# Block kernel: quantised activations transposed by SP-queue DMA instead of TensorE, with the SP program laid out by attention slot

A Trainium2 kernel in raw Bass, reviewed for correctness before it was run.

## The reference

~~~python
import numpy as np
import jax
import jax.numpy as jnp
def _softmax(x, axis=-1):
    return jax.nn.softmax(x, axis=axis)
def _gelu(x):
    return jax.nn.gelu(x, approximate=True)
def _silu(x):
    return jax.nn.silu(x)
def _sigmoid(x):
    return jax.nn.sigmoid(x)
def _layernorm(x, axis=-1, eps=1e-05):
    m = jnp.mean(x, axis=axis, keepdims=True)
    v = jnp.var(x, axis=axis, keepdims=True)
    return (x - m) / jnp.sqrt(v + eps)
def _scatter_add(tgt, idx, src, axis=0):
    return tgt.at[idx].add(src)
def _segment_sum(src, seg, n):
    return jax.ops.segment_sum(src, seg, n)
kernel_name = 'mk_seq_preln_d1_jaxref_r4_848234'
def setup_inputs(seed: int=0):
    np.random.seed(seed)
    _w = jnp.asarray
    def _L0_attn_setup():
        import jax, jax.numpy as jnp
        import numpy as np
        N_EMBD = 256
        N_HEAD = 16
        HEAD_DIM = N_EMBD // N_HEAD
        LATENT_DIM = N_EMBD // 2
        B, T = (4, 512)
        key = jax.random.key(seed)
        ks = jax.random.split(key, 5)
        def init(k, fan_in, fan_out):
            bound = 1.0 / np.sqrt(fan_in)
            return jax.random.uniform(k, (fan_in, fan_out), jnp.float32, -bound, bound)
        return {'x': jax.random.normal(ks[0], (B, T, N_EMBD), jnp.float32), 'Wc_down': init(ks[1], N_EMBD, LATENT_DIM), 'Wq_up': init(ks[2], LATENT_DIM, N_EMBD), 'Wkv_up': init(ks[3], LATENT_DIM, 2 * HEAD_DIM), 'Wc_proj': init(ks[4], N_EMBD, N_EMBD)}
    _L0_attn_in = _L0_attn_setup()
    def _L0_ffn_setup():
        import jax, jax.numpy as jnp
        import numpy as np
        B, S, N_EMBD = (4, 1024, 256)
        HIDDEN = 4 * N_EMBD
        M_BITS_FC = 3
        M_BITS_PROJ = 3
        BLOCK_K = 32
        def block_quant(v, m_bits, bk):
            *lead, K = v.shape
            vb = v.reshape(*lead, K // bk, bk)
            amax = jnp.max(jnp.abs(vb), axis=-1, keepdims=True)
            tiny = jnp.asarray(2.0 ** (-126), v.dtype)
            e = jnp.floor(jnp.log2(jnp.maximum(amax, tiny)))
            scale = jnp.exp2(e - m_bits)
            q = jnp.round(vb / scale) * scale
            q = vb + jax.lax.stop_gradient(q - vb)
            return q.reshape(v.shape)
        def lowprec_linear(x, w, b, m_bits, bk):
            xq = block_quant(x, m_bits, bk)
            wq = block_quant(w, m_bits, bk)
            return jnp.einsum('bsk,nk->bsn', xq, wq) + b
        key = jax.random.key(seed)
        k0, k1, k2 = jax.random.split(key, 3)
        x = jax.random.normal(k0, (B, S, N_EMBD), jnp.float32)
        w_fc = jax.random.normal(k1, (HIDDEN, N_EMBD), jnp.float32) * (1.0 / np.sqrt(N_EMBD))
        b_fc = jnp.zeros((HIDDEN,), jnp.float32)
        w_proj = jax.random.normal(k2, (N_EMBD, HIDDEN), jnp.float32) * (1.0 / np.sqrt(HIDDEN))
        b_proj = jnp.zeros((N_EMBD,), jnp.float32)
        return {'x': x, 'w_fc': w_fc, 'b_fc': b_fc, 'w_proj': w_proj, 'b_proj': b_proj}
    _L0_ffn_in = _L0_ffn_setup()
    _d = {'L0_attn_x': _L0_attn_in['x'], 'L0_attn_Wc_down': _L0_attn_in['Wc_down'], 'L0_attn_Wq_up': _L0_attn_in['Wq_up'], 'L0_attn_Wkv_up': _L0_attn_in['Wkv_up'], 'L0_attn_Wc_proj': _L0_attn_in['Wc_proj'], 'L0_ffn_w_fc': _L0_ffn_in['w_fc'], 'L0_ffn_b_fc': _L0_ffn_in['b_fc'], 'L0_ffn_w_proj': _L0_ffn_in['w_proj'], 'L0_ffn_b_proj': _L0_ffn_in['b_proj']}
    _x0 = _d['L0_attn_x']
    _d['L0_attn_x'] = jax.random.normal(jax.random.fold_in(jax.random.key(seed), 1), (8, 1024, 256), dtype=_x0.dtype)
    del _x0
    return _d
def reference(L0_attn_x, L0_attn_Wc_down, L0_attn_Wq_up, L0_attn_Wkv_up, L0_attn_Wc_proj, L0_ffn_w_fc, L0_ffn_b_fc, L0_ffn_w_proj, L0_ffn_b_proj):
    def _L0_attn_ref(x, Wc_down, Wq_up, Wkv_up, Wc_proj):
        import jax, jax.numpy as jnp
        import numpy as np
        N_EMBD = 256
        N_HEAD = 16
        HEAD_DIM = N_EMBD // N_HEAD
        LATENT_DIM = N_EMBD // 2
        B, T = (4, 512)
        Bsz, Tlen, C = x.shape
        latent = x @ Wc_down
        q = (latent @ Wq_up).reshape(Bsz, Tlen, N_HEAD, HEAD_DIM)
        kv = latent @ Wkv_up
        k, v = (kv[..., :HEAD_DIM], kv[..., HEAD_DIM:])
        scale = 1.0 / np.sqrt(HEAD_DIM)
        att = jnp.einsum('bthd,bsd->bhts', q, k) * scale
        causal = jnp.tril(jnp.ones((Tlen, Tlen), dtype=bool))
        att = jnp.where(causal[None, None], att, -jnp.inf)
        att = jax.nn.softmax(att, axis=-1)
        y = jnp.einsum('bhts,bsd->bthd', att, v).reshape(Bsz, Tlen, C)
        return y @ Wc_proj
    def _L0_ffn_ref(x, w_fc, b_fc, w_proj, b_proj):
        import jax, jax.numpy as jnp
        import numpy as np
        B, S, N_EMBD = (4, 1024, 256)
        HIDDEN = 4 * N_EMBD
        M_BITS_FC = 3
        M_BITS_PROJ = 3
        BLOCK_K = 32
        def block_quant(v, m_bits, bk):
            *lead, K = v.shape
            vb = v.reshape(*lead, K // bk, bk)
            amax = jnp.max(jnp.abs(vb), axis=-1, keepdims=True)
            tiny = jnp.asarray(2.0 ** (-126), v.dtype)
            e = jnp.floor(jnp.log2(jnp.maximum(amax, tiny)))
            scale = jnp.exp2(e - m_bits)
            q = jnp.round(vb / scale) * scale
            q = vb + jax.lax.stop_gradient(q - vb)
            return q.reshape(v.shape)
        def lowprec_linear(x, w, b, m_bits, bk):
            xq = block_quant(x, m_bits, bk)
            wq = block_quant(w, m_bits, bk)
            return jnp.einsum('bsk,nk->bsn', xq, wq) + b
        h = lowprec_linear(x, w_fc, b_fc, M_BITS_FC, BLOCK_K)
        h = jax.nn.gelu(h, approximate=False)
        return lowprec_linear(h, w_proj, b_proj, M_BITS_PROJ, BLOCK_K)
    x = L0_attn_x
    x = x + _L0_attn_ref(_layernorm(x, axis=-1), L0_attn_Wc_down, L0_attn_Wq_up, L0_attn_Wkv_up, L0_attn_Wc_proj)
    x = x + _L0_ffn_ref(_layernorm(x, axis=-1), L0_ffn_w_fc, L0_ffn_b_fc, L0_ffn_w_proj, L0_ffn_b_proj)
    return x
_drawn_inputs = setup_inputs
def setup_inputs(seed=0):
    import zlib
    import numpy as np
    out = dict(_drawn_inputs(seed))
    spreads = {'L0_ffn_b_fc': (0.0, 0.1), 'L0_ffn_b_proj': (0.0, 0.1)}
    factors = {}
    for name, (base, spread) in spreads.items():
        noise = np.random.default_rng([zlib.crc32(name.encode()), seed]).standard_normal(out[name].shape)
        drawn = base * np.exp(spread * noise) if base else spread * noise
        out[name] = jnp.asarray(drawn.astype(out[name].dtype))
    for name, factor in factors.items():
        out[name] = (out[name] * factor).astype(out[name].dtype)
    return out
~~~

## The kernel before

This version passed the check below.

Parts that the change does not touch are left out, as marked.

~~~python
from contextlib import ExitStack
import concourse.bass as bass
from concourse import mybir
F32 = mybir.dt.float32
BF16 = mybir.dt.bfloat16
I32 = mybir.dt.int32
ALU = mybir.AluOpType
ACT = mybir.ActivationFunctionType
AX = mybir.AxisListType
P = 128
B, T, C = 8, 1024, 256
H, D = 16, 16
F = 1024
NT = T // P
CHUNK = 512
NCH = T // CHUNK
KC = C // P
KF = F // P
BLK = 32
MBITS = 3
GROUP = 4
NG = H // GROUP
SCALE = 1.0 / float(D) ** 0.5
EPS = 1e-5
SAFE_SCORE = 80.0
SAFE_PRODUCT = 0.95 * SAFE_SCORE / (D * SCALE)
PAIRS = [(0, 0), (0, 1), (1, 0), (0, 2), (1, 1), (2, 0)]
NP_ = len(PAIRS)
MAXROW = NP_ * D
KROWS = MAXROW + 3
PART3 = 2 * D
EXP_MASK = 0x7F800000
HALF_BIT = 0x00400000
ROUND = float(2 ** (23 - MBITS))
P_SLOTS = 5
FREE = 1
LAG = 3
def attention_tiles():
    tiles, units = [], []
    for g in range(NG):
        for c in range(NCH):
            for kb in range((c + 1) * CHUNK // P):
                q0 = max(kb * P, c * CHUNK)
                w = (c + 1) * CHUNK - q0
                per = 2 if w > 256 else 4
                for h0 in range(0, GROUP, per):
                    tiles.append(dict(g=g, c=c, kb=kb, heads=list(range(h0, h0 + per)), q0=q0, w=w,
                                      step=512 if w > 256 else w, diag=kb * P >= c * CHUNK, unit=len(units)))
                units.append(dict(g=g, c=c, kb=kb, first=kb == 0, last=kb == (c + 1) * CHUNK // P - 1,
                                  tiles=[n for n, t in enumerate(tiles) if t["unit"] == len(units)]))
    return tiles, units
TILES, UNITS = attention_tiles()
NTILE, NUNIT = len(TILES), len(UNITS)
DIAGS = [n for n, t in enumerate(TILES) if t["diag"]]
NYACC = NG * NCH
PV_AT = [u["tiles"][-1] + LAG for u in UNITS]
Y_AT = [PV_AT[n] for n, u in enumerate(UNITS) if u["last"]]
PROJECT = [("T", 0, 0), ("T", 0, 1), ("LAT", 0), ("Q", 0, 0), ("Q", 0, 1), ("K", 0), ("V", 0),
           ("T", 1, 0), ("T", 1, 1), ("LAT", 1), ("Q", 1, 0), ("Q", 1, 1), ("K", 1), ("V", 1), ("FLAG",)]
PROJECT_AT = dict(zip(PROJECT, [11, 12, 13, 18, 21, 25, 28, 33, 35, 37, 40, 43, 47, 50, 54]))
FEED = [("PROJ", t) for t in range(NT // 2)] + [("XT", u) for u in range(2)]
FEED += [x for j in range(NT) for x in (("HT", j), ("F2", j))]
HIDDEN_AT = [31 + 41 * j // (NT - 1) for j in range(NT)]
FEED_AT = dict(zip(FEED, [14, 15, 16, 17, 25, 28] + [x for j in HIDDEN_AT for x in (j + 4, j + 7)]))
FFN1_AT = 30
QUANT_X_AT = [22, 24]
QUANT_H_AT = HIDDEN_AT
LN1_AT = [3, 4, 5, 6]
RSTD1_AT, NORM1_AT = 7, [9, 10]
AMAX_AT = 52
FLAG_LOAD_AT = NTILE - 5
RSTD2_AT, NORM2_AT = 18, [20, 21]
RECIP_AT = [Y_AT[3] + 5, Y_AT[7] + 5]
SCALE_AT = [Y_AT[3] + 11, Y_AT[7] + 11]
WEIGHT_QUANT_AT = [9, 12]
WEIGHTS = [(w, i) for w in ("fc", "proj") for i in range(2)]
WEIGHTS_AT = dict(zip(WEIGHTS, [18, 21, 24, 27]))
N_PROJECT, N_FEED = len(PROJECT), len(FEED)
def ring(attend, feed):
    return [x for n in range(NTILE) for x in [("S", n)] * attend + [("G", j) for j in range(NT) if n == FFN1_AT] * feed]
def at(table, slot):
    return [k for k, v in table.items() if v == slot]
def wait(eng, sem, value):
    if isinstance(value, int) and value <= 0:
        return
    eng.wait_ge(sem, value)
def hold(eng, sem, tick, value):
    wait(eng, sem, value)
    eng.sem_inc(tick, 1)
def block_kernel(nc, x, wc_down, wq_up, wkv_up, wc_proj, w_fc, b_fc, w_proj, b_proj, out):
    ctx = ExitStack()
    with ctx:
        def sb(name, shape, dt):
            return ctx.enter_context(nc.sbuf_tensor(name, shape, dt))
        def psum(name, shape, dt=F32):
            return ctx.enter_context(nc.psum_tensor(name, shape, dt))
        def sem(name):
            return ctx.enter_context(nc.semaphore(name))
        ident_f = sb("ident_f", [P, P], F32)
        ident_b = sb("ident_b", [P, P], BF16)
        future = sb("future", [P, P], F32)
        neg_half = sb("neg_half", [P, NT], F32)
# ... lines 103 to 114 left out
        rstd = sb("rstd", [P, NT], F32)
        xn_t = sb("xn_t", [P, KC, CHUNK], F32)
        lat_t = sb("lat_t", [P, CHUNK], F32)
        qs = sb("qs", [P, KC, 3, T], BF16)
        q_rest = sb("q_rest", [P, KC, CHUNK], F32)
        ks = sb("ks", [D, 3, T], BF16)
        k_rest = sb("k_rest", [D, CHUNK], F32)
        k_next = sb("k_next", [MAXROW, T], BF16)
        v_next = sb("v_next", [P, NT, D], F32)
        amax_q = sb("amax_q", [P, KC * NCH], F32)
        amax_k = sb("amax_k", [D, NCH], F32)
        amax = sb("amax", [P, 2], F32)
        bound = sb("bound", [1, 4], F32)
        safe = sb("safe", [1, 1], I32)
        q_rows = sb("q_rows", [MAXROW + D, H, T], BF16)
        k_rows = sb("k_rows", [KROWS, T], BF16)
        v_ones = sb("v_ones", [P, NT, 2 * D], F32)
        probs = sb("probs", [P, P_SLOTS, 2 * CHUNK], F32)
        y_raw = sb("y_raw", [P, 2, T], F32)
        y_t = sb("y_t", [P, KC, T], F32)
        den = sb("den", [P, KC, T], F32)
        den_dense = sb("den_dense", [P, KC, 8 * T // P], F32)
        x1 = sb("x1", [P, NT, C], F32)
        stats2 = sb("stats2", [P, NT, 6], F32)
        mv2 = sb("mv2", [P, NT, 2], F32)
        rstd2 = sb("rstd2", [P, NT], F32)
        xn2 = sb("xn2", [P, NT, C], F32)
        xq = sb("xq", [P, NT, C], BF16)
        xq_t = sb("xq_t", [P, KC, T], BF16)
        x_exp = sb("x_exp", [P, 2, T // BLK], F32)
        h = sb("h", [P, NT, F], F32)
        hq = sb("hq", [P, 2, F], BF16)
        hq_t = sb("hq_t", [P, 2, KF, P], BF16)
        h_exp = sb("h_exp", [P, 2, F // BLK], F32)
        s_copy = xn_t[:, :, :].rearrange("p k t -> p (k t)")
        neg_max = sb("neg_max", [P, NT, H], F32)
        nm_rest = sb("nm_rest", [P, NT, H], F32)
        nm_parts = sb("nm_parts", [P, NT, 3, H], BF16)
        nm_t = sb("nm_t", [3 * H, T], BF16)
        score = psum("score", [P, 2, 2 * CHUNK])
        yacc = psum("yacc", [P, 2, CHUNK])
        pj = psum("pj", [P, CHUNK])
        fd = psum("fd", [P, CHUNK])
        fd_b = fd[:, :].bitcast(BF16)
        score_b = [score[:, s, :].bitcast(BF16) for s in range(2)]
        w_in = sem("w_in"); ffw_in = sem("ffw_in"); bias_in = sem("bias_in"); bias3_in = sem("bias3_in")
        pool_const = sem("pool_const"); const_ready = sem("const_ready"); ones_ready = sem("ones_ready")
        wquant = sem("wquant"); w_tr = sem("w_tr"); w_ready = sem("w_ready"); bias_split = sem("bias_split")
        x_in = sem("x_in"); ln1_stats = sem("ln1_stats"); ln1_mv = sem("ln1_mv"); ln1_rstd = sem("ln1_rstd")
        xn_done = sem("xn_done"); pj_mm = sem("pj_mm"); pj_read = sem("pj_read"); q_hi = sem("q_hi"); q_lo = sem("q_lo")
        k_hi = sem("k_hi"); k_lo = sem("k_lo"); k_in = sem("k_in"); q_out = [sem(f"q_out{m}") for m in range(KC)]; q_in = [sem(f"q_in{m}") for m in range(KC)]; zeros_out = sem("zeros_out")
        amax_parts = sem("amax_parts"); amax_done = sem("amax_done"); flag_done = sem("flag_done")
        k_ready = sem("k_ready"); v_ready = sem("v_ready")
        s_mm = sem("s_mm"); exp_done = sem("exp_done"); mask_done = sem("mask_done"); pv_done = sem("pv_done")
        y_read = sem("y_read"); y_out = [sem(f"y_out{i}") for i in range(2)]; y_in = sem("y_in")
        den_in = sem("den_in"); rden_out = sem("rden_out")
        recip_done = sem("recip_done"); yn_done = sem("yn_done")
        x1_in = sem("x1_in"); fd_mm = sem("fd_mm"); fd_read = sem("fd_read"); ln2_stats = sem("ln2_stats")
        ln2_mv = sem("ln2_mv"); ln2_rstd = sem("ln2_rstd"); xn2_done = sem("xn2_done"); xq_done = sem("xq_done")
        ffn1_mm = sem("ffn1_mm"); gelu_done = sem("gelu_done"); hq_done = sem("hq_done"); out_done = sem("out_done")
        rm_mm = sem("rm_mm"); rm_read = sem("rm_read"); rm_max = sem("rm_max"); rm_split = sem("rm_split")
        rm_tr = sem("rm_tr"); rm_rows = sem("rm_rows"); rm_in = sem("rm_in")
        pool_tick = sem("pool_tick"); dve_tick = sem("dve_tick"); sp_tick = sem("sp_tick"); pe_tick = sem("pe_tick")
        NRM = NT * H
        RM_IN = 3 * H * 16
        Q_IN = NP_ * 16
        K_IN = NP_ * 16
        x_v = x.rearrange("b (j p) c -> b p j c", p=P)
        out_v = out.rearrange("b (j p) c -> b p j c", p=P)
        q_dram = nc.dram_tensor("q_dram", (H, PART3, 3, T), BF16, kind="Internal").ap()
        y_dram = nc.dram_tensor("y_dram", (H, 2 * D, T), F32, kind="Internal").ap()
        rden_dram = nc.dram_tensor("rden_dram", (H, T), F32, kind="Internal").ap()
        w_fc_raw = h[:, 0:2, :].rearrange("p a (t k) -> p (a t) k", k=C)
        w_proj_raw = h[:, 2:4, :]
        w_fc_q = xq[:, :, :].rearrange("p j c -> p (j c)")
        w_proj_q = hq[:, :, :].rearrange("p a f -> p (a f)")
        bias_row = xn2[0:1, :, :].rearrange("p k t -> p (k t)")[:, 0:F + C]
        bias_parts = x1[0:1, :, :].rearrange("p k t -> p (k t)").bitcast(BF16)[:, 0:3 * (F + C)].rearrange(
            "p (s n) -> p s n", s=3)
        w_exp = [x_exp[:, :, :].rearrange("p a n -> p (a n)"), h_exp[:, :, :].rearrange("p a n -> p (a n)")]
# ... lines 195 to 211 left out
        def _(sp):
            sp.sem_inc(out_done, FREE)
            sp.dma_start(xa[:, :, :], x_v[0]).then_inc(x_in, 16)
            sp.dma_start(wd[:, :, :], wc_down.rearrange("(k p) n -> p k n", p=P)).then_inc(w_in, 16)
            sp.dma_start(wq[:, :], wq_up).then_inc(w_in, 16)
# ... lines 217 to 223 left out
            sp.dma_start(q_dram[:, D:PART3, 2, :].rearrange("h d t -> d h t"),
                         zero_rows[:, :].unsqueeze(1).broadcast_to([D, H, T])).then_inc(zeros_out, 16)
            def heads(m):
                return slice(8 * m, 8 * m + 8)
            def store_queries(c, m):
                hold(sp, q_lo, sp_tick, c * 4 + 2 + m + 1)
                wait(sp, q_in[m], c * Q_IN)
                sp.dma_start(q_dram[heads(m), 0:D, :, :].rearrange("h d a t -> h d (a t)"),
                             qs[:, m, :, :].rearrange("p a t -> p (a t)")).then_inc(q_out[m], 16)
            def spread_queries(c, m):
                hold(sp, q_out[m], sp_tick, c * 16 + 16)
                wait(sp, s_mm, c * NTILE - NTILE + (m + 1) * NTILE // KC)
                for i, (a, _) in enumerate(PAIRS):
                    rows = PART3 if a == 2 else D
                    sp.dma_start(q_rows[i * D:i * D + rows, heads(m), :],
                                 q_dram[heads(m), 0:rows, a, :].rearrange("h d t -> d h t")).then_inc(q_in[m], 16)
            def spread_keys(c):
                wait(sp, k_lo, c * 2 + 2)
                wait(sp, k_ready, c)
                for i, (_, a) in enumerate(PAIRS):
                    sp.dma_start(k_next[i * D:(i + 1) * D, :], ks[:, a, :]).then_inc(k_in, 16)
            def store_y(b, g):
                if g % 2 == 0:
                    hold(sp, y_in, sp_tick, (2 * b + g // 2 - 1) * 32)
                wait(sp, y_read, b * NYACC + 2 * g + 2)
                sp.dma_start(y_dram[g * GROUP:(g + 1) * GROUP].rearrange("h d t -> (h d) t"),
                             y_raw[:, g % 2, :]).then_inc(y_out[g % 2], 16)
            def gather_y(b, m):
                for i in range(2):
                    hold(sp, y_out[i], sp_tick, (2 * b + m + 1) * 16)
                wait(sp, rden_out, (2 * b + m) * 16)
                sp.dma_start(den_dense[:, m, :], y_dram[heads(m), D, :].rearrange("h (c n) -> h c n", c=P // 8)).then_inc(den_in, 16)
                if m == 0:
                    wait(sp, fd_mm, b * N_FEED - N_FEED + NT // 2)
                sp.dma_start(y_t[:, m, :], y_dram[heads(m), 0:D, :]).then_inc(y_in, 16)
            def spread_reciprocals(b, m):
                wait(sp, recip_done, 2 * b + m + 1)
                sp.dma_start(rden_dram[heads(m), :].rearrange("h (c n) -> (h c) n", c=P // 8),
                             den_dense[:, m, :]).then_inc(rden_out, 16)
                wait(sp, rden_out, (2 * b + m + 1) * 16)
                sp.dma_start(den[:, m, :], rden_dram[heads(m), :].unsqueeze(1).broadcast_to([8, D, T])).then_inc(y_in, 16)
            def load_flag(c):
                hold(sp, flag_done, sp_tick, 3 * c + 3)
                return sp.value_load(safe[0:1, 0:1], min_val=0, max_val=1)
            def step(b, project, attend, feed):
                if project and attend:
                    wait(sp, pj_mm, b * N_PROJECT + PROJECT.index(("T", 1, 1)) + 1)
                    sp.dma_start(xa[:, :, :], x_v[b + 1]).then_inc(x_in, 16)
                if attend:
                    flag = load_flag(b)
                    with sp.If(flag < 1):
                        spread_queries(b, 1)
                        row_maxima(b)
                if feed:
                    store_y(b - 1, 3)
                    gather_y(b - 1, 1)
                    wait(sp, out_done, 16 * b - 16 + FREE)
                    sp.dma_start(x1[:, :, :], x_v[b - 1]).then_inc(x1_in, 16)
                    spread_reciprocals(b - 1, 1)
                if attend:
                    with sp.If(flag > 0):
                        spread_queries(b, 1)
                if attend and not feed:
                    sp.wait_ge(bias_split, 5)
                    for s in range(3):
                        sp.dma_start(bias3[s:s + 1, :], bias_parts[0:1, s, :]).then_inc(bias3_in, 16)
                if attend:
                    store_y(b, 0)
                    store_y(b, 1)
                    gather_y(b, 0)
                    spread_reciprocals(b, 0)
                if project:
                    store_queries(b + 1, 0)
                    store_queries(b + 1, 1)
                    spread_keys(b + 1)
                    if not attend:
                        sp.wait_ge(zeros_out, 16)
                    spread_queries(b + 1, 0)
                    next_flag = load_flag(b + 1)
                    with sp.If(next_flag > 0):
                        sp.sem_inc(rm_in, RM_IN)
                if attend:
                    store_y(b, 2)
                if feed:
                    wait(sp, fd_read, b * N_FEED + FREE)
                    sp.dma_start(out_v[b - 1], x1[:, :, :]).then_inc(out_done, 16)
            def row_maxima(b):
                for m in range(KC):
                    wait(sp, q_in[m], (b + 1) * Q_IN)
                wait(sp, rm_rows, b + 1)
                for s in range(3):
                    for hh in range(H):
                        sp.dma_start(q_rows[MAXROW + s:MAXROW + s + 1, hh, :],
                                     nm_t[s * H + hh:s * H + hh + 1, :]).then_inc(rm_in, 16)
            run(sp, step)
            sp.wait_ge(rden_out, 32 * B)
            for i in range(2):
                sp.wait_ge(q_out[i], 16 * B)
                sp.wait_ge(y_out[i], 32 * B)
            sp.wait_ge(out_done, 16 * B + FREE)
        @block.gpsimd
        def _(pool):
            gp = nc.gpsimd
            gp.memset(ident_f[:, :], 0.0).then_inc(pool_const, 1)
            gp.memset(ident_b[:, :], 0.0).then_inc(pool_const, 1)
            gp.memset(future[:, :], 0.0).then_inc(pool_const, 1)
            gp.memset(ones3[:, :], 0.0).then_inc(pool_const, 1)
# ... lines 331 to 335 left out
            pool.wait_ge(pool_const, 5)
            for m in (ident_f, ident_b):
                gp.affine_select(out=m[:, :], in_=m[:, :], compare_op=ALU.not_equal, fill=1.0, base=0,
                                 pattern=[[-1, P]], channel_multiplier=1)
# ... lines 340 to 365 left out
            def scale_outputs(b, m):
                hold(pool, y_in, pool_tick, (2 * b + m + 1) * 32)
                gp.tensor_tensor(y_t[:, m, :], y_t[:, m, :], den[:, m, :], op=ALU.mult).then_inc(yn_done, 1)
            def step(b, project, attend, feed):
                for s in range(NTILE):
                    if project:
# ... lines 372 to 387 left out
        def _(act):
            def exp_tile(b, n, slot):
                t = TILES[n]
                wait(act, s_mm, b * NTILE + n + 1)
                before = n - P_SLOTS
                unit = TILES[before]["unit"] - NUNIT * (before < 0)
                wait(act, pv_done, b * NUNIT + unit + 1)
                nc.scalar.activation(p_view(t, n % P_SLOTS), score_view(t, slot), ACT.Exp, scale=SCALE).then_inc(exp_done, 1)
            def gelu_tile(a, j, slot):
                wait(act, ffn1_mm, a * NT + j + 1)
                wait(act, hq_done, a * 4 * NT + FREE)
                nc.scalar.activation(h[:, j, :], score[:, slot, :], ACT.Gelu).then_inc(gelu_done, 1)
            def step(b, project, attend, feed):
                for pos, (kind, n) in enumerate(ring(attend, feed)):
                    if kind == "S":
# ... lines 403 to 407 left out
        def _(dve):
# ... lines 409 to 437 left out
            def weight_piece(piece):
                w, i = piece
                dve.wait_ge(w_tr, WEIGHTS.index(piece) + 1)
                dst = (w_fc_t if w == "fc" else w_proj_t)[:, :, :].rearrange("p k n -> p (k n)")
                v.tensor_copy(dst[:, i * 1024:(i + 1) * 1024], fd_b).then_inc(w_ready, 1)
            def row_maxima(b):
                for qb in range(NT):
                    with dve.Fori(0, H) as hh:
                        unit = b * NRM + qb * H + hh
                        dve.wait_ge(rm_max, unit + FREE)
                        dve.wait_ge(rm_mm, unit + 1)
                        if qb:
                            v.tensor_copy(s_copy[:, 0:qb * P], score[:, 0, 0:qb * P])
                        v.tensor_tensor(s_copy[:, qb * P:qb * P + P], score[:, 0, qb * P:qb * P + P], future[:, :],
                                        op=ALU.add).then_inc(rm_read, 1)
                        dve.wait_ge(rm_read, unit + 1 + FREE)
                        v.tensor_reduce(neg_max[:, qb, bass.ds(hh, 1)], s_copy[:, 0:qb * P + P], AX.X, ALU.max,
                                        negate=True).then_inc(rm_max, 1)
                wait(dve, rm_max, b * NRM + NRM + FREE)
                v.tensor_copy(nm_parts[:, :, 0, :], neg_max[:, :, :]).then_inc(rm_split, 1)
                wait(dve, rm_split, 5 * b + 1)
# ... lines 459 to 479 left out
            def project_piece(c, piece):
                wait(dve, pj_mm, c * N_PROJECT + PROJECT.index(piece) + 1)
                kind = piece[0]
                if kind == "T":
# ... lines 484 to 494 left out
                elif kind == "K":
                    u = piece[1]
                    wait(dve, k_in, c * K_IN)
                    wait(dve, k_lo, c * 2 + u)
                    cols = slice(u * CHUNK, (u + 1) * CHUNK)
                    first_parts([ks[:, i, cols] for i in range(2)], k_rest[:, :], pj[0:D, :], k_hi, c * 4 + 2 * u,
                                c * N_PROJECT + PROJECT.index(piece) + 1, amax_k[:, u:u + 1])
                elif kind == "V":
                    u = piece[1]
                    v.tensor_copy(v_next[:, 4 * u:4 * u + 4, :],
# ... lines 505 to 513 left out
                    v.tensor_copy(safe[0:1, 0:1], bound[0:1, 3:4]).then_inc(flag_done, 1)
            def feed_piece(a, piece):
                wait(dve, fd_mm, a * N_FEED + FEED.index(piece) + 1)
                kind, n = piece
                if kind == "PROJ":
                    wait(dve, x1_in, a * 16 + 16)
                    two = x1[:, 2 * n:2 * n + 2, :]
                    v.tensor_tensor(two, fd[:, :].rearrange("p (j c) -> p j c", c=C), two, op=ALU.add).then_inc(fd_read, 1)
                    wait(dve, fd_read, a * N_FEED + FEED.index(piece) + 1 + FREE)
                    for j in (2 * n, 2 * n + 1):
                        v.bn_stats(stats2[:, j, :], x1[:, j, :]).then_inc(ln2_stats, 1)
                    if n == NT // 2 - 1:
                        hold(dve, ln2_stats, dve_tick, a * NT + NT)
                        for j in range(NT):
                            v.bn_aggr(mv2[:, j, :], stats2[:, j, :]).then_inc(ln2_mv, 1)
                elif kind == "XT":
                    v.tensor_copy(xq_t[:, :, n * CHUNK:(n + 1) * CHUNK],
                                  fd_b.rearrange("p (k t) -> p k t", k=KC)).then_inc(fd_read, 1)
                elif kind == "HT":
                    v.tensor_copy(hq_t[:, n % 2, :, :], fd_b.rearrange("p (k t) -> p k t", k=KF)).then_inc(fd_read, 1)
                else:
                    v.tensor_tensor(x1[:, n, :], fd[:, 0:C], x1[:, n, :], op=ALU.add).then_inc(fd_read, 1)
            def quantise_x(a, u):
                wait(dve, xn2_done, a * NT + 4 * u + 4)
                half = slice(4 * u, 4 * u + 4)
                quantise(blocks(xq[:, half, :].rearrange("p j c -> p (j c)")), x_exp[:, u, :],
                         blocks(xn2[:, half, :].rearrange("p j c -> p (j c)")), xq_done, a * 8 + 4 * u)
            def quantise_h(a, j):
                wait(dve, gelu_done, a * NT + j + 1)
                if j >= 2:
                    wait(dve, fd_mm, a * N_FEED + FEED.index(("HT", j - 2)) + 1)
                quantise(blocks(hq[:, j % 2, :]), h_exp[:, j % 2, :], blocks(h[:, j, :]), hq_done, (a * NT + j) * 4 + FREE)
            def copy_y(b, n):
                u = UNITS[n]
                e = u["g"] * NCH + u["c"]
                wait(dve, pv_done, b * NUNIT + n + 1)
                wait(dve, y_out[u["g"] % 2], (2 * b + u["g"] // 2) * 16)
                v.tensor_copy(y_raw[:, u["g"] % 2, u["c"] * CHUNK:(u["c"] + 1) * CHUNK], yacc[:, e % 2, :]).then_inc(y_read, 1)
            def reciprocals(b, m):
                wait(dve, den_in, (2 * b + m + 1) * 16)
                v.reciprocal(den_dense[:, m, :], den_dense[:, m, :]).then_inc(recip_done, 1)
            def normalise(dst, src, mv_, rstd_, rstd_sem, done, c, half):
                hold(dve, rstd_sem, dve_tick, 2 * c + 2)
                for j in range(4 * half, 4 * half + 4):
                    v.tensor_scalar(dst[:, j, :], src[:, j, :], mv_[:, j, 0:1], rstd_[:, j:j + 1],
                                    op0=ALU.subtract, op1=ALU.mult).then_inc(done, 1)
            def statistics(c, i):
# ... lines 561 to 563 left out
                if i == NT // 2 - 1:
                    hold(dve, ln1_stats, dve_tick, c * NT + NT)
                    for j in range(NT):
                        v.bn_aggr(mv[:, j, :], stats[:, j, :]).then_inc(ln1_mv, 1)
            def largest(c):
                wait(dve, amax_parts, (c + 1) * 6)
                v.tensor_reduce(amax[:, 0:1], amax_q[:, :], AX.X, ALU.max).then_inc(amax_done, 1)
                v.tensor_reduce(amax[0:D, 1:2], amax_k[:, :], AX.X, ALU.max).then_inc(amax_done, 1)
            def step(b, project, attend, feed):
                if attend:
                    wait(dve, k_in, (b + 1) * K_IN)
                    wait(dve, s_mm, b * NTILE)
                    v.tensor_copy(k_rows[0:MAXROW, :], k_next[:, :]).then_inc(k_ready, 1)
                    hold(dve, flag_done, dve_tick, 3 * b + 3)
# ... lines 578 to 624 left out
        def _(pe):
# ... lines 626 to 629 left out
            def weight_piece(piece):
# ... lines 631 to 637 left out
                else:
                    for k in range(4):
                        for t in range(KC):
                            at_ = t * F + (4 * i + k) * P
                            last = transpose(fd_b[:, k * C + t * P:k * C + t * P + P], w_proj_q[:, at_:at_ + P], ident_b[:, :])
                last.then_inc(w_tr, 1)
            def row_maxima(b):
                for m in range(KC):
# ... lines 646 to 648 left out
                for qb in range(NT):
                    with pe.Fori(0, H) as hh:
                        pe.wait_ge(rm_read, b * NRM + qb * H + hh + FREE)
                        nk = qb * P + P
                        for k0 in range(0, nk, CHUNK):
                            k1 = min(nk, k0 + CHUNK)
                            last = mm(score[:, 0, k0:k1], q_rows[0:MAXROW, hh, qb * P:qb * P + P],
                                      k_rows[0:MAXROW, k0:k1], start=True, stop=True)
                        last.then_inc(rm_mm, 1)
                hold(pe, rm_split, pe_tick, 5 * b + 5)
                for qb in range(NT):
                    last = transpose(score_b[1][0:3 * H, qb * P:qb * P + P],
                                     nm_parts[:, qb, :, :].rearrange("p s h -> p (s h)"), ident_b[:, :])
                last.then_inc(rm_tr, 1)
                wait(pe, rm_rows, b + 1)
            def scores(b, n, slot, user):
# ... lines 665 to 668 left out
                if n == 0:
                    wait(pe, k_ready, b + 1)
                    wait(pe, rm_in, (b + 1) * RM_IN)
                for i, j in enumerate(t["heads"]):
                    last = mm(score[:, slot, i * t["step"]:i * t["step"] + t["w"]], k_rows[:, t["kb"] * P:t["kb"] * P + P],
                              q_rows[0:KROWS, t["g"] * GROUP + j, t["q0"]:t["q0"] + t["w"]], start=True, stop=True)
                last.then_inc(s_mm, 1)
            def slot_free(b, user):
                kind, n = user
                if kind == "S":
                    wait(pe, exp_done, b * NTILE + n + 1)
                else:
                    wait(pe, gelu_done, b * NT - NT + n + 1)
            def products(b, n):
                u = UNITS[n]
                e = u["g"] * NCH + u["c"]
                wait(pe, exp_done, b * NTILE + u["tiles"][-1] + 1)
                masks = sum(d <= u["tiles"][-1] for d in DIAGS)
                if TILES[u["tiles"][-1]]["diag"]:
# ... lines 688 to 692 left out
                for i in u["tiles"]:
                    t = TILES[i]
                    q = t["q0"] - t["c"] * CHUNK
                    for k, j in enumerate(t["heads"]):
                        last = mm(yacc[32 * j:32 * j + 32, e % 2, q:q + t["w"]], v_ones[:, u["kb"], :],
                                  p_view(t, i % P_SLOTS)[:, k, :], start=u["first"], stop=u["last"])
                last.then_inc(pv_done, 1)
            def project_piece(c, piece):
                idx = c * N_PROJECT + PROJECT.index(piece)
                wait(pe, pj_read, idx)
                kind = piece[0]
                if kind == "T":
                    _, u, k = piece
                    wait(pe, xn_done, c * NT + 4 * u + 4)
                    for i in range(4):
                        last = transpose(pj[:, i * P:i * P + P], xa[:, 4 * u + i, k * P:k * P + P], ident_f[:, :])
                elif kind == "LAT":
                    for k in range(KC):
                        last = mm(pj[:, :], wd[:, k, :], xn_t[:, k, :], start=k == 0, stop=k == KC - 1)
                elif kind == "Q":
                    last = mm(pj[:, :], wq[:, piece[2] * P:piece[2] * P + P], lat_t[:, :], start=True, stop=True)
                elif kind == "K":
                    last = mm(pj[0:D, :], wkv[:, 0:D], lat_t[:, :], start=True, stop=True)
                elif kind == "V":
                    for i in range(4):
                        last = mm(pj[:, i * D:i * D + D], lat_t[:, i * P:i * P + P], wkv[:, D:2 * D], start=True, stop=True)
                else:
                    wait(pe, amax_done, 2 * c + 2)
                    for i in range(2):
                        last = mm(pj[0:1, i * P:i * P + P], amax[:, i:i + 1], ident_f[:, :], start=True, stop=True)
                last.then_inc(pj_mm, 1)
            def feed_piece(a, piece):
                wait(pe, fd_read, a * N_FEED + FEED.index(piece) + FREE)
                kind, n = piece
                if kind == "PROJ":
                    wait(pe, yn_done, 2 * a + 2)
                    for i in range(2):
                        j = 2 * n + i
                        for m in range(KC):
                            last = mm(fd[:, i * C:i * C + C], y_t[:, m, j * P:j * P + P], wc[:, m, :],
                                      start=m == 0, stop=m == KC - 1)
                elif kind == "XT":
                    wait(pe, xq_done, a * 8 + 4 * n + 4)
                    for k in range(KC):
                        for i in range(4):
                            last = transpose(fd_b[:, k * CHUNK + i * P:k * CHUNK + i * P + P],
                                             xq[:, 4 * n + i, k * P:k * P + P], ident_b[:, :])
                elif kind == "HT":
                    wait(pe, hq_done, (a * NT + n) * 4 + 4 + FREE)
                    for k in range(KF):
                        last = transpose(fd_b[:, k * P:k * P + P], hq[:, n % 2, k * P:k * P + P], ident_b[:, :])
                else:
                    mm(fd[:, 0:C], ones3[:, :], bias3[:, F:F + C], start=True, stop=False)
                    for k in range(KF):
                        last = mm(fd[:, 0:C], hq_t[:, n % 2, k, :], w_proj_t[:, k, :], start=False, stop=k == KF - 1)
                last.then_inc(fd_mm, 1)
            def hidden(b, j, slot, user):
                a = b - 1
                slot_free(b, user)
                wait(pe, fd_read, a * N_FEED + FEED.index(("XT", 1)) + 1 + FREE)
                for half in range(2):
                    o = score[:, slot, half * CHUNK:(half + 1) * CHUNK]
                    cols = slice(half * CHUNK, (half + 1) * CHUNK)
                    mm(o, ones3[:, :], bias3[:, cols], start=True, stop=False)
                    for k in range(KC):
                        last = mm(o, xq_t[:, k, j * P:j * P + P], w_fc_t[:, k, cols], start=False, stop=k == KC - 1)
                last.then_inc(ffn1_mm, 1)
            def step(b, project, attend, feed):
                order = ring(attend, feed)
                users = [("S", NTILE - 2 - NTILE), ("S", NTILE - 1 - NTILE)] + order
                pos = {x: i for i, x in enumerate(order)}
                for s in range(NTILE):
                    if project and s == FLAG_LOAD_AT:
                        hold(pe, flag_done, pe_tick, 3 * b + 6)
                        flag = pe.value_load(safe[0:1, 0:1], min_val=0, max_val=1)
                    if attend:
                        i = pos["S", s]
                        scores(b, s, i % 2, users[i])
                    if project:
                        for piece in at(PROJECT_AT, s):
                            project_piece(b + 1, piece)
                    if attend and not feed:
                        for piece in at(WEIGHTS_AT, s):
                            weight_piece(piece)
                        if s == NTILE - 1:
                            pe.wait_ge(bias3_in, 48)
                            pe.wait_ge(w_ready, len(WEIGHTS))
                    if feed:
                        for piece in at(FEED_AT, s):
                            feed_piece(b - 1, piece)
                        if s == FFN1_AT:
                            for j in range(NT):
                                i = pos["G", j]
# ... lines 786 to 798 left out
_INS = ["L0_attn_x", "L0_attn_Wc_down", "L0_attn_Wq_up", "L0_attn_Wkv_up", "L0_attn_Wc_proj",
        "L0_ffn_w_fc", "L0_ffn_b_fc", "L0_ffn_w_proj", "L0_ffn_b_proj"]
def kernel(**inputs):
# ... lines 802 to 807 left out
    for name in _INS:
        a = _np.ascontiguousarray(inputs[name])
        arrays[f"in_{name}"] = a
        args.append(nc.dram_tensor(f"in_{name}", a.shape, _mybir.dt.from_np(a.dtype), kind="ExternalInput").ap())
    args.append(nc.dram_tensor("out_0", (B, T, C), _mybir.dt.float32, kind="ExternalOutput").ap())
# ... lines 813 to 816 left out
~~~

## The change

The feed-forward half used TensorE transposes into `fd` plus VectorE copies to turn `xq` and `hq` into stationary operands. This version issues DMA transposes from the SP queue straight into `xq_t` and `hq_t`, freeing TensorE, VectorE and the `fd` bank for the projection and second linear layer. SP's stores, gathers and transposes are placed at explicit slots of the 80-tile attention schedule. Two pairs of semaphores, `xt_in` and `ht_in`, tell readers that a transpose has landed.

~~~diff
--- before.py
+++ after.py
@@ -57,22 +57,27 @@
 Y_AT = [PV_AT[n] for n, u in enumerate(UNITS) if u["last"]]
 PROJECT = [("T", 0, 0), ("T", 0, 1), ("LAT", 0), ("Q", 0, 0), ("Q", 0, 1), ("K", 0), ("V", 0),
            ("T", 1, 0), ("T", 1, 1), ("LAT", 1), ("Q", 1, 0), ("Q", 1, 1), ("K", 1), ("V", 1), ("FLAG",)]
 PROJECT_AT = dict(zip(PROJECT, [11, 12, 13, 18, 21, 25, 28, 33, 35, 37, 40, 43, 47, 50, 54]))
-FEED = [("PROJ", t) for t in range(NT // 2)] + [("XT", u) for u in range(2)]
-FEED += [x for j in range(NT) for x in (("HT", j), ("F2", j))]
-HIDDEN_AT = [31 + 41 * j // (NT - 1) for j in range(NT)]
-FEED_AT = dict(zip(FEED, [14, 15, 16, 17, 25, 28] + [x for j in HIDDEN_AT for x in (j + 4, j + 7)]))
-FFN1_AT = 30
-QUANT_X_AT = [22, 24]
-QUANT_H_AT = HIDDEN_AT
+FEED = [("PROJ", t) for t in range(NT // 2)] + [("F2", j) for j in range(NT)]
+QUANT_X_AT = [21, 23]
+XT_AT = [23, 25]
+FFN1_AT = 29
+QUANT_H_AT = [30 + 38 * j // (NT - 1) for j in range(NT)]
+HT_AT = [s + 3 for s in QUANT_H_AT]
+FEED_AT = dict(zip(FEED, [14, 15, 16, 17] + [s + 8 for s in QUANT_H_AT]))
 LN1_AT = [3, 4, 5, 6]
 RSTD1_AT, NORM1_AT = 7, [9, 10]
 AMAX_AT = 52
 FLAG_LOAD_AT = NTILE - 5
 RSTD2_AT, NORM2_AT = 18, [20, 21]
-RECIP_AT = [Y_AT[3] + 5, Y_AT[7] + 5]
-SCALE_AT = [Y_AT[3] + 11, Y_AT[7] + 11]
+STORE_Y_AT = [Y_AT[2 * g + 1] + 1 for g in range(NG)]
+GATHER_AT = [STORE_Y_AT[1] + 1, STORE_Y_AT[3] + 1]
+RECIP_AT = [g + 4 for g in GATHER_AT]
+SPREAD_AT = [g + 1 for g in RECIP_AT]
+SCALE_AT = [g + 4 for g in SPREAD_AT]
+STORE_Q_AT, KEYS_AT, SPREAD_Q_AT = [44, 48], 53, 55
+X1_AT, SPREAD_Q1_AT, NEXT_FLAG_AT = 6, 12, 60
 WEIGHT_QUANT_AT = [9, 12]
 WEIGHTS = [(w, i) for w in ("fc", "proj") for i in range(2)]
 WEIGHTS_AT = dict(zip(WEIGHTS, [18, 21, 24, 27]))
 N_PROJECT, N_FEED = len(PROJECT), len(FEED)
@@ -139,9 +144,9 @@
         mv2 = sb("mv2", [P, NT, 2], F32)
         rstd2 = sb("rstd2", [P, NT], F32)
         xn2 = sb("xn2", [P, NT, C], F32)
         xq = sb("xq", [P, NT, C], BF16)
-        xq_t = sb("xq_t", [P, KC, T], BF16)
+        xq_t = sb("xq_t", [P, NT, KC, P], BF16)
         x_exp = sb("x_exp", [P, 2, T // BLK], F32)
         h = sb("h", [P, NT, F], F32)
         hq = sb("hq", [P, 2, F], BF16)
         hq_t = sb("hq_t", [P, 2, KF, P], BF16)
@@ -170,9 +175,9 @@
         den_in = sem("den_in"); rden_out = sem("rden_out")
         recip_done = sem("recip_done"); yn_done = sem("yn_done")
         x1_in = sem("x1_in"); fd_mm = sem("fd_mm"); fd_read = sem("fd_read"); ln2_stats = sem("ln2_stats")
         ln2_mv = sem("ln2_mv"); ln2_rstd = sem("ln2_rstd"); xn2_done = sem("xn2_done"); xq_done = sem("xq_done")
-        ffn1_mm = sem("ffn1_mm"); gelu_done = sem("gelu_done"); hq_done = sem("hq_done"); out_done = sem("out_done")
+        ffn1_mm = sem("ffn1_mm"); gelu_done = sem("gelu_done"); hq_done = sem("hq_done"); xt_in = [sem(f"xt_in{u}") for u in range(2)]; ht_in = [sem(f"ht_in{i}") for i in range(2)]; out_done = sem("out_done")
         rm_mm = sem("rm_mm"); rm_read = sem("rm_read"); rm_max = sem("rm_max"); rm_split = sem("rm_split")
         rm_tr = sem("rm_tr"); rm_rows = sem("rm_rows"); rm_in = sem("rm_in")
         pool_tick = sem("pool_tick"); dve_tick = sem("dve_tick"); sp_tick = sem("sp_tick"); pe_tick = sem("pe_tick")
         NRM = NT * H
@@ -273,41 +278,61 @@
                     flag = load_flag(b)
                     with sp.If(flag < 1):
                         spread_queries(b, 1)
                         row_maxima(b)
-                if feed:
-                    store_y(b - 1, 3)
-                    gather_y(b - 1, 1)
-                    wait(sp, out_done, 16 * b - 16 + FREE)
-                    sp.dma_start(x1[:, :, :], x_v[b - 1]).then_inc(x1_in, 16)
-                    spread_reciprocals(b - 1, 1)
-                if attend:
-                    with sp.If(flag > 0):
-                        spread_queries(b, 1)
                 if attend and not feed:
                     sp.wait_ge(bias_split, 5)
                     for s in range(3):
                         sp.dma_start(bias3[s:s + 1, :], bias_parts[0:1, s, :]).then_inc(bias3_in, 16)
-                if attend:
-                    store_y(b, 0)
-                    store_y(b, 1)
-                    gather_y(b, 0)
-                    spread_reciprocals(b, 0)
-                if project:
-                    store_queries(b + 1, 0)
-                    store_queries(b + 1, 1)
-                    spread_keys(b + 1)
-                    if not attend:
-                        sp.wait_ge(zeros_out, 16)
-                    spread_queries(b + 1, 0)
-                    next_flag = load_flag(b + 1)
-                    with sp.If(next_flag > 0):
-                        sp.sem_inc(rm_in, RM_IN)
-                if attend:
-                    store_y(b, 2)
+                for s in range(NTILE):
+                    for on, c, t in ((attend, b, s), (feed, b - 1, s + NTILE)):
+                        for g in range(NG):
+                            if on and STORE_Y_AT[g] == t:
+                                store_y(c, g)
+                        for m in range(KC):
+                            if on and GATHER_AT[m] == t:
+                                gather_y(c, m)
+                            if on and SPREAD_AT[m] == t:
+                                spread_reciprocals(c, m)
+                    if feed and s == X1_AT:
+                        wait(sp, out_done, 16 * b - 16 + FREE)
+                        sp.dma_start(x1[:, :, :], x_v[b - 1]).then_inc(x1_in, 16)
+                    if attend and s == SPREAD_Q1_AT:
+                        with sp.If(flag > 0):
+                            spread_queries(b, 1)
+                    if feed:
+                        for u in range(2):
+                            if XT_AT[u] == s:
+                                transpose_inputs(b - 1, u)
+                        for j in range(NT):
+                            if HT_AT[j] == s:
+                                transpose_hidden(b - 1, j)
+                    if project:
+                        for m in range(KC):
+                            if STORE_Q_AT[m] == s:
+                                store_queries(b + 1, m)
+                        if KEYS_AT == s:
+                            spread_keys(b + 1)
+                            if not attend:
+                                sp.wait_ge(zeros_out, 16)
+                        if SPREAD_Q_AT == s:
+                            spread_queries(b + 1, 0)
+                        if NEXT_FLAG_AT == s:
+                            next_flag = load_flag(b + 1)
+                            with sp.If(next_flag > 0):
+                                sp.sem_inc(rm_in, RM_IN)
                 if feed:
                     wait(sp, fd_read, b * N_FEED + FREE)
                     sp.dma_start(out_v[b - 1], x1[:, :, :]).then_inc(out_done, 16)
+            def transpose_inputs(a, u):
+                hold(sp, xq_done, sp_tick, a * 8 + 4 * u + 4)
+                sp.dma_start_transpose(xq_t[:, 4 * u:4 * u + 4, :, :].rearrange("p j k t -> p (j k) t"),
+                                       xq[:, 4 * u:4 * u + 4, :].rearrange("p j c -> p (j c)")).then_inc(xt_in[u], 16)
+            def transpose_hidden(a, j):
+                hold(sp, hq_done, sp_tick, (a * NT + j) * 4 + 4 + FREE)
+                if j >= 2:
+                    hold(sp, fd_mm, sp_tick, a * N_FEED + FEED.index(("F2", j - 2)) + 1)
+                sp.dma_start_transpose(hq_t[:, j % 2, :, :], hq[:, j % 2, :]).then_inc(ht_in[j % 2], 16)
             def row_maxima(b):
                 for m in range(KC):
                     wait(sp, q_in[m], (b + 1) * Q_IN)
                 wait(sp, rm_rows, b + 1)
@@ -525,13 +550,8 @@
                     if n == NT // 2 - 1:
                         hold(dve, ln2_stats, dve_tick, a * NT + NT)
                         for j in range(NT):
                             v.bn_aggr(mv2[:, j, :], stats2[:, j, :]).then_inc(ln2_mv, 1)
-                elif kind == "XT":
-                    v.tensor_copy(xq_t[:, :, n * CHUNK:(n + 1) * CHUNK],
-                                  fd_b.rearrange("p (k t) -> p k t", k=KC)).then_inc(fd_read, 1)
-                elif kind == "HT":
-                    v.tensor_copy(hq_t[:, n % 2, :, :], fd_b.rearrange("p (k t) -> p k t", k=KF)).then_inc(fd_read, 1)
                 else:
                     v.tensor_tensor(x1[:, n, :], fd[:, 0:C], x1[:, n, :], op=ALU.add).then_inc(fd_read, 1)
             def quantise_x(a, u):
                 wait(dve, xn2_done, a * NT + 4 * u + 4)
@@ -540,9 +560,9 @@
                          blocks(xn2[:, half, :].rearrange("p j c -> p (j c)")), xq_done, a * 8 + 4 * u)
             def quantise_h(a, j):
                 wait(dve, gelu_done, a * NT + j + 1)
                 if j >= 2:
-                    wait(dve, fd_mm, a * N_FEED + FEED.index(("HT", j - 2)) + 1)
+                    wait(dve, ht_in[j % 2], (a * NT // 2 + j // 2) * 16)
                 quantise(blocks(hq[:, j % 2, :]), h_exp[:, j % 2, :], blocks(h[:, j, :]), hq_done, (a * NT + j) * 4 + FREE)
             def copy_y(b, n):
                 u = UNITS[n]
                 e = u["g"] * NCH + u["c"]
@@ -730,33 +750,24 @@
                         j = 2 * n + i
                         for m in range(KC):
                             last = mm(fd[:, i * C:i * C + C], y_t[:, m, j * P:j * P + P], wc[:, m, :],
                                       start=m == 0, stop=m == KC - 1)
-                elif kind == "XT":
-                    wait(pe, xq_done, a * 8 + 4 * n + 4)
-                    for k in range(KC):
-                        for i in range(4):
-                            last = transpose(fd_b[:, k * CHUNK + i * P:k * CHUNK + i * P + P],
-                                             xq[:, 4 * n + i, k * P:k * P + P], ident_b[:, :])
-                elif kind == "HT":
-                    wait(pe, hq_done, (a * NT + n) * 4 + 4 + FREE)
-                    for k in range(KF):
-                        last = transpose(fd_b[:, k * P:k * P + P], hq[:, n % 2, k * P:k * P + P], ident_b[:, :])
                 else:
+                    wait(pe, ht_in[n % 2], (a * NT // 2 + n // 2 + 1) * 16)
                     mm(fd[:, 0:C], ones3[:, :], bias3[:, F:F + C], start=True, stop=False)
                     for k in range(KF):
                         last = mm(fd[:, 0:C], hq_t[:, n % 2, k, :], w_proj_t[:, k, :], start=False, stop=k == KF - 1)
                 last.then_inc(fd_mm, 1)
             def hidden(b, j, slot, user):
                 a = b - 1
                 slot_free(b, user)
-                wait(pe, fd_read, a * N_FEED + FEED.index(("XT", 1)) + 1 + FREE)
+                wait(pe, xt_in[j // 4], a * 16 + 16)
                 for half in range(2):
                     o = score[:, slot, half * CHUNK:(half + 1) * CHUNK]
                     cols = slice(half * CHUNK, (half + 1) * CHUNK)
                     mm(o, ones3[:, :], bias3[:, cols], start=True, stop=False)
                     for k in range(KC):
-                        last = mm(o, xq_t[:, k, j * P:j * P + P], w_fc_t[:, k, cols], start=False, stop=k == KC - 1)
+                        last = mm(o, xq_t[:, j, k, :], w_fc_t[:, k, cols], start=False, stop=k == KC - 1)
                 last.then_inc(ffn1_mm, 1)
             def step(b, project, attend, feed):
                 order = ring(attend, feed)
                 users = [("S", NTILE - 2 - NTILE), ("S", NTILE - 1 - NTILE)] + order
~~~

## The check

The check is the build for the chip, then a run in the instruction-level simulator with its race detector on. The run must end, and the outputs must be finite and agree with the reference within bounds. The ways it can end:

A. it passes
B. a data race: two accesses to the same memory (SBUF, PSUM or DRAM) that nothing orders, a PSUM bank conflict among them
C. a semaphore race: a wait that different increments can meet, or an increment or clear that is not ordered with a wait and can change what the wait sees
D. deadlock or hang: instructions wait on each other for ever, whether the build finds the cycle, the simulator stops, or the run times out
E. NaN or inf turns up in an output or on the way
F. wrong values: finite, but they differ from the reference by more than the check allows
G. a read of memory that was never written or still holds another tile's data, or an access out of bounds
H. the build refuses the kernel: no space, an operand or instruction that the hardware rules do not allow, or a check of the builder such as low-precision accumulation
I. the chip stops the program with an error

## The review, before the run

**Schedule.** `NTILE` is 80 and `Y_AT` is [8, 22, 28, 42, 48, 62, 68, 82]. That gives `STORE_Y_AT` [23, 43, 63, 83], `GATHER_AT` [44, 84], `RECIP_AT` [48, 88], `SPREAD_AT` [49, 89] and `SCALE_AT` [53, 93]. `QUANT_H_AT` is 30, 35, 40, 46, 51, 57, 62, 68. `HT_AT` runs 33 to 71 and F2 runs 38 to 76, all inside one step.

**Deadlock, since SP blocks in order.**
- Slot 23 needs `y_read` from DVE slot 22 and `xq_done` from slot 21. PE needs `xt_in` only at slot 29, after SP slot 25.
- Each `transpose_hidden(j)` needs `hq_done` three slots earlier and F2(j-2). For j=2 at slot 43, F2(0) ran at 38 on the DMA issued at 33. For j=7 at 71, F2(5) ran at 65 on the DMA issued at 60.
- DVE's `ht_in` wait at slot 40 needs SP slot 33; the one at 68 needs SP slot 60.
- `store_queries` now precedes `spread_reciprocals(b, 0)`. Pool blocks on `y_in` at slot 53, so its `q_lo` for the piece at slot 43 must come earlier in Pool's order. Those lines are not shown, but the project slots put it there.
- The bias load now precedes `spread_queries(0, 1)`. `bias_split` must not depend on scores 40 and up. Weight quantising at slots 9 and 12 suggests it does not.
- Carried work lands at slots 3, 4 and 9, before the scale at 13 and PROJ at 14. The first and last steps keep the old relative order.

**Counts.** `ht_in[i]` gains four DMAs per step. PE waits for `(4a + n//2 + 1) * 16` and DVE for `(4a + j//2) * 16`, exactly DMA n and DMA j-2. `xt_in[u]` gains one per step, matching `a * 16 + 16`. `N_FEED` is 12 with one `fd_mm` and one `fd_read` per piece. `gather_y` still waits for the four PROJ pieces, which come first.

**Semaphore sharing.** DMA j follows `fd_mm` of F2(j-2), which PE issues after its `ht_in` wait, so two DMAs never share a counter in flight. Across steps, `hq_done` follows DVE's read of the last F2. `xt_in` is ordered by the gelu chain below.

**Buffer reuse.**
- `xq`: the next `quantise_x` follows DVE's wait on `gelu_done` for j=7. That follows `ffn1_mm`, which follows PE's wait on both `xt_in`. Safe with no direct wait.
- `xq_t`: the same chain reaches SP through `xq_done`. Tiles 0–3 are read while the second half may still be arriving, but the bytes are disjoint.
- `hq`: guarded by `ht_in` for j≥2, and for j<2 by DVE's earlier F2 reads.
- `hq_t`: guarded by the `fd_mm` hold, with the same carry for j<2.
- `x1`, `y_raw`, `den`, `den_dense`, `q_dram`: their SP order is unchanged.
- `fd`: fewer users, same `fd_read` handshake.

**Layout.** The intended map is `out[p, block, t] = in[t, block*128 + p]`. For `xq` the block is j*KC + k, giving `xq_t[:, j, k, :]`, which `hidden` reads. For `hq` the block is k, as F2 reads. Both are bf16, 128 partitions and aligned. The Trainium skill's DMA page makes plain transposes HWDGE-only, 2-byte, into SBUF with partitions in multiples of 16; all hold. Its warning about two transposing streams does not apply, since only SP transposes.

**Score ring.** `FFN1_AT` moves to 29. A full step still has 88 entries, so slot parity holds. Exp 29 needs the unit of tile 24, whose products run at slot 27.

**Numerics.** The transpose is exact and the matmul order is unchanged.

**Least trust.** `a * NT // 2` divides what may be a loop-register expression; elsewhere in the code shown `//` acts on Python integers. The other doubt is whether `dma_start_transpose` accepts an SBUF source of 128×1024 with a three-dimensional destination in block order. A refusal would be H, and another block order F.

Chances: A 64%, B 6%, C 3%, D 6%, E 1%, F 7%, G 1%, H 11%, I 1%.

Forecast: A.

## The result

The version passed the check.

## Which parts matter

Each of these was run through the same check:

- the change without its part at lines 277 to 306 (from `if feed:`) of the kernel before: deadlocked ("DeadlockException: Deadlock detected! / simulate(): machine quiescent with 18 timeline(s) still parked — deadlock: /   core 0 I-1055: parked on SemWait { wait: SyncWait { sync_type: semaphore, id: 134, ant_name: Some("exp_done"), wait_mode: sem_ge_reg, wait_value: None, wait_reg: Some("Pool_tmp_1052") }, receive_overhead_ns: 8 }")

## Why

The run settles that this version passes. The places below explain why; apart from the single left-out part, each slip named is not run.

**SP issues in order, so its program must interleave with PE.** The new wait is `wait(pe, xt_in[j // 4], a * 16 + 16)` in `hidden`. PE reaches it at slot `FFN1_AT = 29`, after the scores of that slot and before those of slot 30. The increments come from `transpose_inputs` at SP slots 23 and 25. In a step that also attends, `store_y(b, 0)` at slot 23 stands before them in SP order, and it needs `y_read` from the copies due at slots 8 and 22.

A slip would have been to place the transposes after `gather_y(b, 0)`. That needs `store_y(b, 1)`, whose `y_read` comes from the copy at slot 42, behind PE scores that follow its slot-29 wait. SP and PE would then wait on each other (not run).

**The left-out part.** With lines 277 to 306 of the kernel before kept in place of the new SP body, nothing calls `transpose_inputs` or `transpose_hidden`. The first `hidden` then waits for an `xt_in` increment that no line issues. PE stops before the scores of slot 30, and exponentials run dry. The printed parking, on `exp_done` by a Pool register, fits. The message prints one timeline of 18 and does not name `xt_in`, so this chain is read from the code. The run shows that the rest of the change does not work with the old SP body; it does not separate the missing calls from the old order, nor test the slot numbers.

**Hidden-layer pairs.** `transpose_hidden` runs at 33, 38, 43, 49, 54, 60, 65 and 71; F2 runs at 38, 43, 48, 54, 59, 65, 70 and 76. From j = 2 on, SP holds for `FEED.index(("F2", j - 2)) + 1`, and F2(j-2) itself waited for DMA j-2. For j below 2, the hold on `hq_done` follows the previous step's F2 pieces through `gelu_done` and `ffn1_mm`. So the overwritten half of `hq_t` has been read, and two DMAs on one `ht_in` counter are never in flight together. With one counter for both halves, increments of DMA j+1 could have met the wait for DMA j. The Trainium skill's page on DMA bandwidth and descriptors asks for one semaphore per in-flight slot for this reason.

**Counts.** Each `ht_in` gains 4 × 16 per step. PE's `(a * NT // 2 + n // 2 + 1) * 16` is 64a plus 16 for each DMA of that parity up to n. DVE's `(a * NT // 2 + j // 2) * 16` stops at DMA j-2, the last reader of that half of `hq`. Keeping the old `FEED.index(("HT", j - 2))` would have failed, since the entry is gone.

**`xq` and `xq_t` have no direct guard.** Later `quantise_x` calls follow DVE's wait on `gelu_done` for j = 7. That follows `ffn1_mm`, and PE issued it only after waiting on both `xt_in` counters. The same chain reaches SP through `xq_done`. With j outermost in `xq_t`, the two halves are disjoint bytes, so the second transpose may land while tiles 0 to 3 are read.

**Layout.** The DMA input is (j k) blocks of 128 columns, and `hidden` now reads `xq_t[:, j, k, :]`. Keeping the old `[P, KC, T]` shape with this block order would have mixed k and token tile. Outputs that agree with the reference show that the block order assumed is the one simulated.

**Not settled.** How much slack each slot has, and whether `a` is a register in that `//`. The build took the expression and the waits were right. The DVE and Pool slot loops are not printed, so their half of the ordering is inferred.

## On a chip

The pass does not show that the chip's transpose engine meets these transfers as simulated: the skill's DMA page asks for 32-byte SBUF alignment, and while the slice offsets in the code are multiples of 2048 bytes, the base addresses of `xq`, `hq` and their transposed tiles are not shown. The same page warns of silent corruption between different transposing DMA streams in flight together, and in the code shown only SP issues DMA transposes.

## The review in hindsight

The forecast was right. The step that decided it was the deadlock trace with real slots, "PE needs `xt_in` only at slot 29, after SP slot 25", together with the check that each `transpose_hidden(j)` depends on an earlier `hq_done` and, from j = 2 on, on an F2 whose own DMA was issued earlier. The left-out run fits that reading: with the calls gone, the program stops.

The review also closed `xq` reuse by following the chain through `gelu_done` and `ffn1_mm` where no direct wait exists.

The two doubts it named under least trust, the `//` on a possible register expression and the operand form of `dma_start_transpose`, could not be closed from the printed code. The pass shows that neither was a fault here. No real flaw stands out.

## What to carry to other kernels

When work moves from a compute engine to DMAs that one engine issues in program order, list that engine's instructions in order and check that each wait before the new transfer, its own waits included, can be met without anything that waits for the transfer. Issue order does not order the completions of the DMAs. Then check that each increment a new wait needs has a call that issues it: leaving out the issuing body here gave a deadlock whose printed wait was on another semaphore. Give transfers that can be in flight together separate semaphores where a wait is for one of them and not for all, and recount every wait when entries leave a shared sequence.
